# A change to a kernel

A Trainium2 kernel in raw Bass for eight cores. Each change is traced through the code before it is run; then its result is given, and at the end why.

## The inputs

From the reference program:

~~~python
kernel_name = 'mk_seq_postln_d1_jaxref_1024_2b0b7f'
~~~

The reference program's inputs, by name, type and shape, before any split over the cores:

~~~text
L0_attn_x: float32 [4, 4096, 1024]
L0_attn_W_in: float32 [1024, 3072]
L0_attn_b_in: float32 [3072]
L0_attn_k0: float32 [1, 1024, 128]
L0_attn_k1: float32 [1, 1024, 128]
L0_attn_gamma: float32 [1024]
L0_attn_beta: float32 [1024]
L0_attn_W_out: float32 [1024, 1024]
L0_attn_b_out: float32 [1024]
L0_ffn_norm1_w: float32 [1024]
L0_ffn_w1: float32 [4096, 1024]
L0_ffn_act_scale: float32 [1]
L0_ffn_act_bias: float32 [1]
L0_ffn_norm2_w: float32 [4096]
L0_ffn_w2: float32 [1024, 4096]
~~~

## The kernel

This version passes the check below. Parts that the changes do not touch are left out, as marked.

~~~python
import numpy as np
import ml_dtypes
import concourse.bass as bass
import concourse.mybir as mybir
from concourse.bass_utils import run_bass_kernel_spmd
F32 = mybir.dt.float32
BF16 = mybir.dt.bfloat16
F16 = mybir.dt.float16
F8 = mybir.dt.float8e4
OP = mybir.AluOpType
ACT = mybir.ActivationFunctionType
AX = mybir.AxisListType.X
BFnp = ml_dtypes.bfloat16
D = 1024
OPROJ = 3072
HID = 4096
KS = 128
TILE = 128
NHALO = 2
NT = 16
NALL = NHALO + NT
NWELEM = float(HID * D)
_TRIG_NAMES = ("wf1a", "wf1b", "wf2a", "wf2b", "winv1", "nwinv1", "winv2",
               "mc", "mi", "mb")
def _phase_pair(phase_int, sgn):
    P = np.mod(phase_int, 256).astype(np.int64)
    S = np.asarray(sgn, np.float64).copy()
    quarter = (P % 64 == 0)
    v0 = np.select([P == 0, P == 64, P == 128, P == 192], [0.0, 1.0, 0.0, -1.0])
    S = np.where(quarter, S * v0, S)
    P = np.where(quarter, 64, P)
    return P.astype(np.float32), S.astype(np.float32)
def _host_consts():
    N = 256
# ... lines 35 to 37 left out
    def put(name, phase, sgn):
        P, S = _phase_pair(phase, np.broadcast_to(np.asarray(sgn, np.float64),
                                                  P0.shape))
        c["P_" + name] = P
        c["SGN_" + name] = S
# ... lines 43 to 51 left out
    fr = np.arange(128)[:, None]
# ... lines 53 to 75 left out
_CONST_SPECS = (("trig_p", [128, 1280], BF16), ("trig_s", [128, 1280], BF16),
                ("ones_sq", [128, 128], F32))
_ENGS = ("tensor", "vector", "scalar", "gpsimd", "sync")
_DMA_LANES = {"DS": 12, "DQ": 12}
_SEMS = (("T", "V", "S", "Q")
         + tuple(f"DS{i}" for i in range(_DMA_LANES["DS"]))
         + tuple(f"DQ{i}" for i in range(_DMA_LANES["DQ"])))
_INC = {"tensor": "T", "vector": "V", "scalar": "S", "gpsimd": "Q"}
class Sch:
    def __init__(self):
        self.ops = {e: [] for e in _ENGS}
        self.cnt = {s: 0 for s in _SEMS}
        self.lane = {"DS": 0, "DQ": 0}
    @staticmethod
    def _flat(toks):
        out = []
        def rec(d):
            if not d:
                return
            if isinstance(d, tuple) and len(d) == 2 and isinstance(d[0], str):
                out.append(d)
                return
            for x in d:
                rec(x)
        rec(tuple(toks))
        return tuple(out)
    def op(self, eng, fn, after=(), inc=True):
        sem = _INC[eng] if inc else None
        if sem:
            self.cnt[sem] += 1
        self.ops[eng].append((fn, self._flat(after), sem, 1))
        return (sem, self.cnt[sem]) if sem else None
    def dma(self, eng, out, in_, after=(), **kw):
        q = "DQ" if eng == "gpsimd" else "DS"
        sem = f"{q}{self.lane[q]}"
        self.lane[q] = (self.lane[q] + 1) % _DMA_LANES[q]
        after = self._flat(after)
        if self.cnt[sem] > 0:
            after = after + ((sem, self.cnt[sem]),)
        self.cnt[sem] += 16
        self.ops[eng].append((lambda e: e.dma_start(out=out, in_=in_, **kw), after, sem, 16))
        return (sem, self.cnt[sem])
    def everything(self):
        return tuple((s, v) for s, v in self.cnt.items() if v > 0)
    def replay(self, eng_name, e, sems):
        waited = {}
        for fn, after, sem, by in self.ops[eng_name]:
            need = {}
            for s, v in after:
                if waited.get(s, 0) < v:
                    waited[s] = v
                    need[s] = v
# ... lines 128 to 136 left out
    def __init__(self, nc):
        self.nc = nc
        self.base = (nc.sbuf_base + 31) // 32 * 32
        self.total = nc.sbuf_top - self.base
        self.cur = 0
    def alloc(self, name, shape, dtype):
        per_part = int(np.prod(shape[1:])) * mybir.dt.size(dtype)
        off = (self.cur + 31) // 32 * 32
        self.cur = off + per_part
        assert self.cur <= self.total, \
            f"SBUF arena overflow at {name}: {self.cur} > {self.total}"
        return self.nc.alloc_sbuf_tensor_at(name, shape, dtype,
                                            offset=self.base + off)
def build_nc():
    nc = bass.Bass("TRN2", target_bir_lowering=False)
    dram = {}
    def din(name, shape, dtype=F32):
        dram[name] = nc.dram_tensor(name, shape, dtype, kind="ExternalInput").ap()
        return dram[name]
# ... lines 156 to 163 left out
    W_out = din("W_out", [D, D])
    b_out = din("b_out", [1, D])
    nw1_r = din("nw1_r", [1, D])
    w1_t = din("w1_t", [D, HID])
    as_i = din("as_i", [1, 1])
    ab_i = din("ab_i", [1, 1])
    nw2_r = din("nw2_r", [1, HID])
# ... lines 171 to 173 left out
    out_d = nc.dram_tensor("out", [NT * TILE, D], F32, kind="ExternalOutput").ap()
    sc_xp = nc.dram_tensor("sc_xp", [NT * TILE, D], BF16, kind="Internal").ap()
    ar = Arena(nc)
    A = ar.alloc
    ones_sq = A("ones_sq", [128, 128], F32)
# ... lines 179 to 181 left out
    gamma_s = A("gamma_s", [128, 8], F32)
    beta_s = A("beta_s", [128, 8], F32)
    cc = A("cc", [128, 4], F32)
    asab = A("asab", [128, 2], F32)
# ... lines 186 to 188 left out
    nw1r = A("nw1r", [128, D], BF16)
# ... lines 190 to 192 left out
    bnst = A("bnst", [128, 24], F32)
    ss2 = A("ss2", [128, 4 * NT], F32)
    am2 = A("am2", [128, 4 * NT], F32)
    stg = [A(f"stg{i}", [128, 1024], F32) for i in range(3)]
    o_wq1 = ar.cur
    wq1 = A("wq1", [128, 8 * HID], F8)
    o_wq2 = ar.cur
    wq2a = A("wq2a", [128, 16 * D], F8)
    o_free = ar.cur
    Wg = [A(f"Wg{g}", [128, 8 * D], BF16) for g in range(3)]
    Wo = A("Wo", [128, 8 * D], BF16)
    Ktab = [[A(f"K{k}{n}", [128, D], BF16) for n in "CIB"] for k in range(2)]
    beff = [A(f"beff{g}", [128, D], BF16) for g in range(3)]
    bo = A("bo", [128, D], BF16)
    xr = [A(f"xr{i}", [128, D], F32) for i in range(4)]
    xn = [A(f"xn{i}", [128, D], BF16) for i in range(2)]
    xnT = [A(f"xnT{i}", [128, D], BF16) for i in range(3)]
    v_b = [A(f"v{i}", [128, D], BF16) for i in range(2)]
    x1_b = A("x1b", [128, D], BF16)
    x2_b = A("x2b", [128, D], BF16)
    y1 = [A(f"y1_{i}", [128, D], BF16) for i in range(2)]
    y2 = A("y2", [128, D], BF16)
    y2T = A("y2T", [128, D], BF16)
    Pb = [A(f"Pb{i}", [128, D], BF16) for i in range(4)]
    xpo = A("xpo", [128, D], BF16)
    ar.cur = o_wq1
    wst = [A(f"wst{i}", [128, D], F32) for i in range(8)]
    ar.cur = o_wq2
    stg += [A(f"stg{i}", [128, 1024], F32) for i in range(3, 7)]
    ar.cur = o_free + 8 * D * 2
    tg = [A(f"tg{i}", [128, 1280], BF16) for i in range(2)]
    tg += [A(f"tg{i}", [128, 1280], F32) for i in range(2, 5)]
    ar.cur = o_free
    wq2b = A("wq2b", [128, 16 * D], F8)
    nw2r = A("nw2r", [128, HID], BF16)
    t1 = A("t1", [128, D], F32)
    sqj = A("sqj", [128, D], BF16)
    xq1 = A("xq1", [128, D], BF16)
    xq1T = [A(f"xq1T{i}", [128, D], BF16) for i in range(2)]
    r1s = [A(f"r1s{i}", [128, D], F32) for i in range(2)]
    t2f = [A(f"t2f{i}", [128, D], F32) for i in range(4)]
    q16 = [A(f"q16{i}", [128, D], F16) for i in range(2)]
    xq2o = [A(f"xq2o{i}", [128, D], BF16) for i in range(2)]
    xq2T = [A(f"xq2T{i}", [128, D], BF16) for i in range(4)]
    xp_t = [A(f"xp{i}", [128, D], BF16) for i in range(3)]
    out_t = A("outb", [128, D], F32)
    sch = Sch()
    op, dma = sch.op, sch.dma
    from contextlib import ExitStack
    ctx = ExitStack()
    ps = [ctx.enter_context(nc.psum_tensor(f"ps{i}", [128, 1024], F32)) for i in range(4)]
    sems = {s: ctx.enter_context(nc.semaphore("sem_" + s)) for s in _SEMS}
    free = {}
    F = free.get
    turn = [0, 1, 2]
    def rot():
        i = turn.pop(0)
        turn.append(i)
        return i, F(f"ps{i}")
    def half(i, h):
        return ps[i][:, h * 512:(h + 1) * 512]
    def act(out, in_, func, after=(), **kw):
        return op("scalar", lambda e: e.activation(out, in_, func, **kw), after)
    def tt(out, a, b, o, after=()):
        return op("vector", lambda e: e.tensor_tensor(out, a, b, o), after)
    def ts(out, a, s1, s2, o0, o1=None, after=()):
        if o1 is None:
            return op("vector", lambda e: e.tensor_scalar(out, a, s1, None, o0), after)
        return op("vector", lambda e: e.tensor_scalar(out, a, s1, s2, o0, o1), after)
    def stt(out, a, s, b, o0, o1, after=()):
        return op("vector", lambda e: e.scalar_tensor_tensor(out, a, s, b, o0, o1), after)
    def table(sid, after=()):
        op("scalar", lambda e: e.add_instruction(mybir.InstLoadActFuncSet(
            name=nc.get_next_instruction_name(), act_func_set_id=sid, ins=[], outs=[])),
           after, inc=False)
# ... lines 268 to 271 left out
        if sin_set is None and ACT.Sin in fs:
# ... lines 273 to 276 left out
    MAGIC = 12582912.0
# ... lines 278 to 281 left out
    def xsrc(j):
        return x_halo[j * TILE:(j + 1) * TILE, :] if j < NHALO else \
            x_own[(j - NHALO) * TILE:(j - NHALO + 1) * TILE, :]
    tok_x, tok_ln1, tok_xn, tok_xnT, tok_xadd = {}, {}, {}, {}, {}
    tok_v, tok_x1, tok_x2, tok_y1, tok_y2, tok_y2T = {}, {}, {}, {}, {}, {}
    tok_r, tok_ln2, tok_st, out_ps = {}, {}, {}, {}
    def xload(j):
        tok_x[j] = dma("sync", xr[j % 4][:], xsrc(j), (F(f"xr{j % 4}"),))
    xload(0)
    tok_bt = dma("sync", beta_s[:], beta_t)
    tok_ones = dma("sync", ones_sq[:], dram["c_ones_sq"])
    tok_gm = dma("sync", gamma_s[:], gamma_t)
    tok_tp = dma("sync", tg[0][:], dram["c_trig_p"])
    tok_bin = [dma("sync", stg[g][0:1, :], b_in[:, g * D:(g + 1) * D]) for g in range(3)]
# ... lines 296 to 299 left out
    tok_wst = [None] * 24
    def wst_load(p, after=()):
        g, c = divmod(p, 8)
        tok_wst[p] = dma("gpsimd", wst[p % 8][:],
                         W_in[c * 128:(c + 1) * 128, g * D:(g + 1) * D], after)
# ... lines 305 to 311 left out
    tok_trig = {}
    def trig_steps():
        tP, tS, tA, tB, tC = (t[:] for t in tg)
        k = ts(tA, tP, _chi, None, OP.mult, after=(tok_tp,))
        yield
        k = stt(tB, tP, _clo, tA, OP.mult, OP.add, (k,))
        yield
        k = ts(tA, tP, 128.5, None, OP.is_gt, after=(k,))
        yield
        k = stt(tC, tA, -_thi, tB, OP.mult, OP.add, (k,))
        yield
        k = stt(tB, tA, -_tlo, tC, OP.mult, OP.add, (k,))
        table(sin_set)
        k = act(tC, tB, ACT.Sin, (k,))
        table(sqrt_set)
        yield
        yield
        tok_trig["k"] = tt(trigk[:], tg[4][:, 896:1280], tg[1][:, 896:1280], OP.mult, (k, tok_ts))
        tok_trig["f"] = tt(trig[:], tg[4][:, 0:896], tg[1][:, 0:896], OP.mult)
        yield
    wf = {n: trig[:, i * 128:(i + 1) * 128] for i, n in enumerate(_TRIG_NAMES[:7])}
    km = [trigk[:, i * 128:(i + 1) * 128] for i in range(3)]
    betab = stg[5]
    tok_bb = None
    for c in range(8):
        tok_bb = ts(betab[:, c * 128:(c + 1) * 128], ones_sq[:], beta_s[:, c:c + 1], None,
                    OP.mult, after=(tok_ones, tok_bt))
    def ln_stats(pre, j, buf, sink, after):
        o = 5 * j
        nmu, var, std, rs, nmr = (ln[pre][:, o + i:o + i + 1] for i in range(5))
        a = act(sink[:], buf[:], ACT.Identity, after, scale=-1.0 / (32.0 * D), accum_out=nmu)
        b = act(sink[:], buf[:], ACT.Square, (a,), scale=1.0 / 32.0, bias=nmu, accum_out=var)
        return act(std, var, ACT.Sqrt, (b, tok_c), bias=eps5)
    def ln_tiny(pre, j, tok):
        o = 5 * j
        nmu, var, std, rs, nmr = (ln[pre][:, o + i:o + i + 1] for i in range(5))
        a = op("vector", lambda e: e.reciprocal(rs, std), (tok,))
        return ts(nmr, nmu, rs, 32.0, OP.mult, OP.mult, (a,))
    def ln_norm(pre, j, buf, dst, tok):
        o = 5 * j
        rs, nmr = ln[pre][:, o + 3:o + 4], ln[pre][:, o + 4:o + 5]
        return act(dst[:], buf[:], ACT.Identity, (tok,), scale=rs, bias=nmr)
    def ln1_stats(j):
        t = ln_stats("1", j, xr[j % 4], xn[j % 2], (tok_x[j], F(f"xn{j % 2}")))
        tok_ln1[j] = ln_tiny("1", j, t)
    def ln1_norm(j):
        tok_xn[j] = ln_norm("1", j, xr[j % 4], xn[j % 2], tok_ln1[j])
        if j < NHALO:
            free[f"xr{j % 4}"] = tok_xn[j]
        tok_xnT[j] = dma("sync", xnT[j % 3][:].rearrange("p (j r) -> p j r", j=8), xn[j % 2][:],
                         (tok_xn[j], F(f"xnT{j % 3}")), transpose=True)
        free[f"xn{j % 2}"] = tok_xnT[j]
    tok_wg = [None] * 3
    tok_beff = [None] * 3
    def third(g, pieces):
        i, fr = 3, F("ps3")
        mm = ev = None
        for c in pieces:
            p = g * 8 + c
            for h in range(2):
                mm = op("tensor", (lambda c, p, h: lambda e: e.matmul(
                    half(i, h), betab[:, c * 128:(c + 1) * 128],
                    wst[p % 8][:, h * 512:(h + 1) * 512], start=(c == 0), stop=False,
                    skip_group_check=True))(c, p, h),
                    (tok_wst[p], tok_bb, fr if c == 0 else None), inc=(h == 1))
            ev = ts(Wg[g][:, c * D:(c + 1) * D], wst[p % 8][:], gamma_s[:, c:c + 1], None,
                    OP.mult, after=(tok_wst[p], tok_gm))
            if p + 8 < 24:
                wst_load(p + 8, (mm, ev))
            if g == 0:
                next(trig_gen, None)
        if c == 7:
            for h in range(2):
                mm = op("tensor", (lambda h: lambda e: e.matmul(
                    half(i, h), ones_sq[0:1, :], stg[g][0:1, h * 512:(h + 1) * 512],
                    start=False, stop=True, skip_group_check=True))(h),
                    (tok_bin[g], tok_ones), inc=(h == 1))
            tok_wg[g] = ev
            tok_beff[g] = op("vector", lambda e: e.tensor_copy(beff[g][:], ps[i][:]), (mm,))
            free[f"ps{i}"] = tok_beff[g]
            free[f"stg{g}"] = mm
        if g == 2 and c == 7:
            free["wst"] = (mm, ev)
            free["stg5"] = mm
    tok_K = [None, None]
    def filters(k_):
        ev = None
        for n in range(3):
            i, fr = rot()
            mm = None
            for h in range(2):
                mm = op("tensor", (lambda n, h, i: lambda e: e.matmul(
                    half(i, h), km[n], stg[3 + k_][:, h * 512:(h + 1) * 512],
                    start=True, stop=True))(n, h, i), (fr, tok_trig["k"], tok_kT[k_]), inc=(h == 1))
            ev = act(Ktab[k_][n][:], ps[i][:], ACT.Identity, (mm,))
            free[f"ps{i}"] = ev
        free[f"stg{3 + k_}"] = mm
        tok_K[k_] = ev
    def project(j, g):
        i, fr = rot()
        mm = None
# ... lines 413 to 422 left out
        return i, mm
    def proj_v(j):
        i, mm = project(j, 0)
        if j == NALL - 1:
            free["Wg0"] = mm
        dst = v_b[j % 2]
        t = tt(dst[:], ps[i][:], beff[0][:], OP.add, (mm, tok_beff[0], F(f"v{j % 2}")))
        free[f"ps{i}"] = t
        if j < NHALO:
            t = ts(dst[:], dst[:], hm_s[:, j:j + 1], None, OP.mult, after=(t, tok_hm))
        tok_v[j] = t
    def proj_gate(j, g):
        i, mm = project(j, g)
        dst = (x1_b, x2_b)[g - 1]
        t = tt(dst[:], ps[i][:], beff[g][:], OP.add, (mm, tok_beff[g], F(f"x{g}")))
        free[f"ps{i}"] = t
        (tok_x1, tok_x2)[g - 1][j] = t
    def conv_fwd(k_, prev, cur, tp, tc):
        banks = []
        for a, b in (("wf1a", "wf1b"), ("wf2a", "wf2b")):
            i, fr = rot()
            mm = None
            for h in range(2):
                s = slice(h * 512, (h + 1) * 512)
                op("tensor", (lambda a, i, h, s: lambda e: e.matmul(
                    half(i, h), wf[a], prev[:, s], start=True, stop=False))(a, i, h, s),
                    (fr, tp, tok_trig["f"]), inc=False)
                mm = op("tensor", (lambda b, i, h, s: lambda e: e.matmul(
                    half(i, h), wf[b], cur[:, s], start=False, stop=True))(b, i, h, s),
                    (tc,), inc=(h == 1))
            banks.append((i, mm))
        return banks
    def conv_prod(k_, banks):
        toks = []
        for n, (re, tab) in enumerate(((0, 0), (0, 1), (1, 1), (1, 2))):
            i, mm = banks[re]
            toks.append(tt(Pb[n][:], ps[i][:], Ktab[k_][tab][:], OP.mult,
                           (mm, tok_K[k_], F(f"Pb{n}"))))
            free[f"ps{i}"] = toks[-1]
        return toks
    def conv_inv(toks):
        i, fr = rot()
        mm = None
        for n, w in enumerate(("winv1", "winv2", "nwinv1", "winv2")):
            for h in range(2):
                s = slice(h * 512, (h + 1) * 512)
                mm = op("tensor", (lambda n, w, h, s: lambda e: e.matmul(
                    half(i, h), wf[w], Pb[n][:, s], start=(n == 0), stop=(n == 3),
                    skip_group_check=True))(n, w, h, s),
                    (fr, toks[n]), inc=(n == 3 and h == 1))
        for n in range(4):
            free[f"Pb{n}"] = mm
        return i, mm
    def gate1(j, i, mm):
        tok_y1[j] = tt(y1[j % 2][:], ps[i][:], x1_b[:], OP.mult,
                       (mm, tok_x1[j], F(f"y1_{j % 2}")))
        free[f"ps{i}"] = tok_y1[j]
        free["x1"] = tok_y1[j]
    def gate2(j, i, mm):
        tok_y2[j] = tt(y2[:], ps[i][:], x2_b[:], OP.mult, (mm, tok_x2[j], F("y2")))
        free[f"ps{i}"] = tok_y2[j]
        free["x2"] = tok_y2[j]
        tok_y2T[j] = dma("sync", y2T[:].rearrange("p (j r) -> p j r", j=8), y2[:],
                         (tok_y2[j], F("y2T")), transpose=True)
        free["y2"] = tok_y2T[j]
    def project_out(j):
        i, fr = rot()
        mm = None
        for h in range(2):
            for c in range(8):
                mm = op("tensor", (lambda h, c: lambda e: e.matmul(
                    half(i, h), y2T[:, c * 128:(c + 1) * 128],
                    Wo[:, c * D + h * 512:c * D + (h + 1) * 512],
                    start=(c == 0), stop=(c == 7)))(h, c),
                    (tok_y2T[j], tok_wo, fr) if h == 0 and c == 0 else (),
                    inc=(h == 1 and c == 7))
        free["y2T"] = mm
        out_ps[j] = (i, mm)
    def residual(j):
        i, mm = out_ps[j]
        b = xr[j % 4]
        tok_r[j] = stt(b[:], b[:], 2.0, ps[i][:], OP.mult, OP.add, (mm, tok_xadd[j]))
        free[f"ps{i}"] = tok_r[j]
    def w_piece(w, n):
        if w == 0:
            c, dc = divmod(n, 8)
            return (w1_t[dc * 128:(dc + 1) * 128, c * 1024:(c + 1) * 1024],
                    wq1[:, dc * HID + c * 1024:dc * HID + (c + 1) * 1024])
        return (w2_t[n * 128:(n + 1) * 128, :],
                (wq2a, wq2b)[n // 16][:, (n % 16) * D:(n % 16 + 1) * D])
# ... lines 513 to 521 left out
        jbuf.append(min(may, key=lambda b: max([-1] + [k for k, x in enumerate(jbuf) if x == b])))
    jnext = [None] * 128
    first = []
    seen = {}
    for k_, b_ in enumerate(jbuf):
        if b_ in seen:
# ... lines 528 to 533 left out
    tok_wqd = {}
    tok_scale = [None, None]
    njob = [0]
    def job_load(k_):
        kind, w, n = jobs[k_]
        b = jbuf[k_]
        jload[k_] = dma("gpsimd", stg[b][:], w_piece(w, n)[0], (F(f"stg{b}"),))
    tok_u = {}
    def whole(k_):
        kind, w, n = jobs[k_]
        if kind == "round" and k_ not in tok_u:
            b = stg[jbuf[k_]]
            tok_u[k_] = op("gpsimd", lambda e: e.tensor_scalar(
                b[:], b[:], wq[w][:, 1:2], MAGIC, OP.mult, OP.add), (jload[k_], tok_scale[w]))
    def work(count):
        for k_ in range(njob[0], min(128, njob[0] + count)):
            kind, w, n = jobs[k_]
            b = stg[jbuf[k_]]
            whole(k_)
            if k_ + 1 < 128:
                whole(k_ + 1)
            if kind == "sum":
                t = act(b[:], b[:], ACT.Abs, (jload[k_],), accum_out=wsum[w][:, n:n + 1])
                tok_wsum[w][n] = t
            else:
                dst = w_piece(w, n)[1]
                over = free["wst"] if w == 0 else free["Wg0"] if n >= 16 else None
                t = act(dst, b[:], ACT.Sign, (tok_u[k_], tok_c, over), bias=nmagic,
                        saturate=False)
                tok_wqd[w, n] = t
            free[f"stg{jbuf[k_]}"] = t
            if jnext[k_] is not None:
                job_load(jnext[k_])
        njob[0] = min(128, njob[0] + count)
    def mean_a(w):
        free[f"tot{w}"] = op("vector", lambda e: e.reduce_sum(
            wq[w][:, 0:1], wsum[w][:], axis=AX), tuple(tok_wsum[w]))
    def mean_b(w):
        i, fr = rot()
        mm = op("tensor", lambda e: e.matmul(ps[i][:, 0:1], ones_sq[:], wq[w][:, 0:1],
                                             start=True, stop=True), (fr, free[f"tot{w}"]))
        t = ts(wq[w][:, 2:3], ps[i][:, 0:1], 1.0 / NWELEM, 1e-5, OP.mult, OP.max, (mm,))
        free[f"ps{i}"] = t
        tok_scale[w] = op("vector", lambda e: e.reciprocal(wq[w][:, 1:2], wq[w][:, 2:3]), (t,))
    def step(i, w_a=0, w_b=0, mean=None):
        c2 = NHALO <= i - 1 < NALL
        c1 = 1 <= i < NALL
        if c2:
            f2 = conv_fwd(1, y1[(i - 2) % 2], y1[(i - 1) % 2], tok_y1[i - 2], tok_y1[i - 1])
            free[f"y1_{i % 2}"] = f2[1][1]
        if NHALO <= i - 2 < NALL:
            residual(i - 2)
        if i + 1 < NALL:
            ln1_norm(i + 1)
        if NHALO <= i - 2 < NALL:
            s2 = ln_stats("2", i - 2, xr[(i - 2) % 4], xpo, (tok_r[i - 2], F("xpo")))
        if c2:
            p2 = conv_prod(1, f2)
        if c1:
            proj_gate(i, 1)
        if mean is not None:
            mean_a(mean)
        if c2:
            g2 = conv_inv(p2)
            gate2(i - 1, *g2)
        if NHALO <= i - 2 < NALL:
            tok_ln2[i - 2] = ln_tiny("2", i - 2, s2)
        work(w_a)
        if NHALO <= i - 2 < NALL:
            j = i - 2
            t = ln_norm("2", j, xr[j % 4], xpo, tok_ln2[j])
            free[f"xr{j % 4}"] = t
            if i + 2 < NALL:
                xload(i + 2)
            tok_st[j] = dma("sync", sc_xp[(j - NHALO) * TILE:(j - NHALO + 1) * TILE, :], xpo[:],
                            (t,))
            free["xpo"] = tok_st[j]
        elif 2 <= i + 2:
            xload(i + 2)
        if c1 and i >= NHALO:
            proj_gate(i, 2)
        if c1:
            f1 = conv_fwd(0, v_b[(i - 1) % 2], v_b[i % 2], tok_v[i - 1], tok_v[i])
            free[f"v{(i + 1) % 2}"] = f1[1][1]
            p1 = conv_prod(0, f1)
        if i + 1 < NALL:
            proj_v(i + 1)
        if mean is not None:
            mean_b(mean)
        work(w_b)
        if c1:
            g1 = conv_inv(p1)
            gate1(i, *g1)
        if 0 <= i + 2 < NALL:
            ln1_stats(i + 2)
        if NHALO <= i < NALL:
            j = i
            tok_xadd[j] = op("gpsimd", (lambda j: lambda e: e.tensor_tensor(
                xr[j % 4][:], xr[j % 4][:], bo[:], OP.add))(j), (tok_xn[j], tok_boh))
        if c2:
            project_out(i - 1)
    trig_gen = trig_steps()
    table(sqrt_set)
    ln1_stats(0)
    ln1_norm(0)
    ln1_stats(1)
    third(0, range(8))
    proj_v(0)
    third(1, range(0, 4))
    step(0)
    filters(0)
    third(1, range(4, 8))
    step(1)
    tok_bo = dma("gpsimd", bo[:], b_out[0, :].partition_broadcast(128))
    tok_as = dma("sync", asab[:, 0:1], as_i[0, :].partition_broadcast(128))
    tok_ab = dma("sync", asab[:, 1:2], ab_i[0, :].partition_broadcast(128))
    filters(1)
    third(2, range(8))
    turn.append(3)
    tok_boh = ts(bo[:], bo[:], 0.5, None, OP.mult, after=(tok_bo,))
    tok_wo = tuple(dma("gpsimd", Wo[:, c * D:(c + 1) * D], W_out[c * 128:(c + 1) * 128, :])
                   for c in range(8))
    for k_ in first:
        job_load(k_)
    tok_nw1 = dma("gpsimd", nw1r[:], nw1_r[0, :].partition_broadcast(128))
    done_sum = [False, False]
    for i in range(2, NALL + 2):
        mean = None
        for w, last in ((0, 31), (1, 87)):
            if njob[0] > last and not done_sum[w]:
                mean, done_sum[w] = w, True
        if i <= 15:
            step(i, 3, 5, mean)
        elif i == 16:
            step(i, 0, 5, mean)
        elif i == 17:
            step(i, 3, 4, mean)
        else:
            step(i, 2, 2, mean)
    assert njob[0] == 128 and all(done_sum)
    over = sch.everything()
    tok_nw2 = dma("gpsimd", nw2r[:], nw2_r[0, :].partition_broadcast(128), over)
    wdone = [tuple(tok_wqd[w, n] for n in range(32)) for w in range(2)]
    def col(buf, n, t, i):
        return buf[:, n * t + i:n * t + i + 1]
    def round_to(dst, src, m_col, toks):
        h = n16[0] % 2
        n16[0] += 1
        a = ts(q16[h][:], src, m_col, 1536.0, OP.mult, OP.add, (toks, F(f"q16{h}")))
        free[f"q16{h}"] = b = ts(dst[0][:], q16[h][:], -1536.0, None, OP.add,
                                 after=(a, F(dst[1])))
        return a, b
    def scale_chain(t, pre, ss, amax, n, w, ss_tok, amax_tok):
        std, rs, c, ic, m, kk = (col(ch, 8, 2 * t + pre, i) for i in range(6))
        a = act(std, ss, ACT.Sqrt, (ss_tok, tok_c), scale=1.0 / n, bias=eps8)
        a = op("vector", lambda e: e.reciprocal(rs, std), (a,))
        cts = ts(c, amax, rs, 1e-5, OP.mult, OP.max, (a, amax_tok))
        a = op("vector", lambda e: e.reciprocal(ic, c), (cts,))
        tm = ts(m, ic, rs, 127.0, OP.mult, OP.mult, (a,))
        tk = ts(kk, c, wq[w][:, 2:3], 1.0 / 127.0, OP.mult, OP.mult)
        return {"m": m, "tm": tm, "k": kk, "tk": tk}
    U, Dn = {}, {}
    n16 = [0]
    def xp_load(t):
        U[t] = {"ld": dma("sync", xp_t[t % 3][:], sc_xp[t * TILE:(t + 1) * TILE, :],
                          (F(f"xp{t % 3}"), tok_st[t + NHALO], over if t < 3 else None))}
    def quant1(t):
        d = U[t]
        xp = xp_t[t % 3]
        ss, am = col(stat, 8, t, 0), col(stat, 8, t, 1)
        a = act(sqj[:], xp[:], ACT.Square, (d["ld"], F("sqj")), accum_out=ss)
        free["sqj"] = a
        b = tt(t1[:], xp[:], nw1r[:], OP.mult, (d["ld"], tok_nw1, F("t1")))
        c = op("vector", lambda e: e.reduce_max(am, t1[:], axis=AX, apply_absolute_value=True),
               (b,))
        d.update(scale_chain(t, 0, ss, am, D, 0, a, c))
        free["t1"], q = round_to((xq1, "xq1"), t1[:], d["m"], (d["tm"], b))
        d["xT"] = dma("sync", xq1T[t % 2][:].rearrange("p (j r) -> p j r", j=8), xq1[:],
                      (q, F(f"xq1T{t % 2}")), transpose=True)
        free["xq1"] = d["xT"]
    def up(t, c):
        i = c % 2
        d = U[t]
        mm = None
        for h in range(2):
            for dc in range(8):
                o = dc * HID + c * 1024 + h * 512
                mm = op("tensor", (lambda dc, h, o: lambda e: e.matmul(
                    half(i, h), xq1T[t % 2][:, dc * 128:(dc + 1) * 128], wq1[:, o:o + 512],
                    start=(dc == 0), stop=(dc == 7)))(dc, h, o),
                    (d["xT"], F(f"ps{i}"), wdone[0] if t == 0 and c == 0 else None)
                    if h == 0 and dc == 0 else (), inc=(h == 1 and dc == 7))
        if c == 3:
            free[f"xq1T{t % 2}"] = mm
        r = r1s[c % 2]
        free[f"ps{i}"] = a = act(r[:], ps[i][:], ACT.Relu, (mm, d["tk"]), scale=d["k"])
        a = act(r[:], r[:], ACT.Square, (a,))
        a = act(t2f[c][:], r[:], ACT.Identity, (a, tok_as, tok_ab, F(f"t2f{c}")),
                scale=asab[:, 0:1], bias=asab[:, 1:2])
        a = act(sqj[:], t2f[c][:], ACT.Square, (a, F("sqj")), accum_out=col(ss2, 4, t, c))
        free["sqj"] = a
        b = tt(t2f[c][:], t2f[c][:], nw2r[:, c * 1024:(c + 1) * 1024], OP.mult, (a, tok_nw2))
        m = op("vector", lambda e: e.reduce_max(col(am2, 4, t, c), t2f[c][:], axis=AX,
                                                apply_absolute_value=True), (b,))
        e_ = Dn.setdefault(t, {"ss": [], "t": [], "am": [], "xT": []})
        e_["ss"].append(a)
        e_["t"].append(b)
        e_["am"].append(m)
    def quant2(t):
        d = Dn[t]
        ss, am = col(stat, 8, t, 2), col(stat, 8, t, 3)
        a = op("vector", lambda e: e.reduce_sum(ss, ss2[:, 4 * t:4 * t + 4], axis=AX),
               tuple(d["ss"]))
        b = op("vector", lambda e: e.reduce_max(am, am2[:, 4 * t:4 * t + 4], axis=AX),
               tuple(d["am"]))
        d.update(scale_chain(t, 1, ss, am, HID, 1, a, b))
    def round2(t, c):
        d = Dn[t]
        o = xq2o[c % 2]
        free[f"t2f{c}"], q = round_to((o, f"xq2o{c % 2}"), t2f[c][:], d["m"], (d["tm"], d["t"][c]))
        x = dma("sync", xq2T[c][:].rearrange("p (j r) -> p j r", j=8), o[:],
                (q, F(f"xq2T{c}")), transpose=True)
        free[f"xq2o{c % 2}"] = x
        d["xT"].append(x)
    def down(t, c):
        i = 2 + t % 2
        d = Dn[t]
        mm = None
        for h in range(2):
            for q in range(8):
                n = c * 8 + q
                o = (n % 16) * D + h * 512
                mm = op("tensor", (lambda q, n, h, o: lambda e: e.matmul(
                    half(i, h), xq2T[c][:, q * 128:(q + 1) * 128],
                    (wq2a, wq2b)[n // 16][:, o:o + 512], start=(c == 0 and q == 0),
                    stop=(c == 3 and q == 7), skip_group_check=True))(q, n, h, o),
                    (d["xT"][c], F(f"ps{i}") if c == 0 else None, wdone[1] if t == 0 else None)
                    if h == 0 and q == 0 else (), inc=(h == 1 and q == 7))
        free[f"xq2T{c}"] = mm
        d["mm"] = mm
    def add_stats(t):
        d = Dn[t]
        i = 2 + t % 2
        a = stt(out_t[:], ps[i][:], d["k"], xp_t[t % 3][:], OP.mult, OP.add,
                (d["mm"], d["tk"], F("outb")))
        free[f"ps{i}"] = a
        free[f"xp{t % 3}"] = a
        bs = bnst[:, 12 * (t % 2):12 * (t % 2) + 12]
        for h in range(2):
            b = op("vector", (lambda h: lambda e: e.bn_stats(
                bs[:, h * 6:(h + 1) * 6], out_t[:, h * 512:(h + 1) * 512]))(h), (a,))
        d["mv"] = op("vector", lambda e: e.bn_aggr(mv3[:, 5 * t:5 * t + 2], bs), (b,))
    def norm(t):
        mu, var, std, rs, nmr = (col(mv3, 5, t, i) for i in range(5))
        a = act(std, var, ACT.Sqrt, (Dn[t]["mv"], tok_c), bias=eps5)
        a = op("vector", lambda e: e.reciprocal(rs, std), (a,))
        a = stt(nmr, mu, -1.0, rs, OP.mult, OP.mult, (a,))
        a = act(out_t[:], out_t[:], ACT.Identity, (a,), bias=nmr, scale=rs)
        free["outb"] = dma("sync", out_d[t * TILE:(t + 1) * TILE, :], out_t[:], (a,))
    for b_ in ("sqj", "t1", "q160", "q161", "xq1", "xq1T0", "xq1T1", "t2f0", "t2f1", "t2f2", "t2f3",
               "xq2o0", "xq2o1", "xq2T0", "xq2T1", "xq2T2", "xq2T3", "outb"):
        free[b_] = over
    xp_load(0)
    quant1(0)
    for s in range(NT + 2):
        t, p, o = s, s - 1, s - 2
        if 0 <= p < NT:
            quant2(p)
            for c in range(3):
                round2(p, c)
        if 0 <= o < NT:
            add_stats(o)
        if t + 1 < NT:
            xp_load(t + 1)
        if t < NT:
            up(t, 0)
            up(t, 1)
        if 0 <= o < NT:
            norm(o)
        if 0 <= p < NT:
            down(p, 0)
            round2(p, 3)
        if t + 1 < NT:
            quant1(t + 1)
        if t < NT:
            up(t, 2)
        if 0 <= p < NT:
            down(p, 1)
        if t < NT:
            up(t, 3)
        if 0 <= p < NT:
            down(p, 2)
            down(p, 3)
    final = sch.everything()
    with nc.Block() as block:
        @block.sync
        def _(e):
            sch.replay("sync", e, sems)
            for s, v in final:
                e.wait_ge(sems[s], v)
        @block.tensor
        def _(e):
            sch.replay("tensor", e, sems)
        @block.vector
        def _(e):
            sch.replay("vector", e, sems)
        @block.scalar
        def _(e):
            sch.replay("scalar", e, sems)
        @block.gpsimd
        def _(e):
            sch.replay("gpsimd", e, sems)
    ctx.close()
    return nc
def kernel(L0_attn_x, L0_attn_W_in, L0_attn_b_in, L0_attn_k0, L0_attn_k1,
# ... lines 849 to 852 left out
    B, T, _ = x.shape
# ... lines 854 to 879 left out
    for core in range(8):
# ... lines 881 to 893 left out
    for core in range(8):
# ... lines 895 to 899 left out
~~~

## The check

Each version is built for the chip and then run in the instruction-level simulator with its race detector on. The run must end, and the outputs must be finite and agree with the reference within bounds. A version can fail by a data race, a semaphore race, a deadlock, NaN or inf, wrong values, a read of memory that it has not written, or a refusal by the build. The simulator fills memory that was never written with NaN and refuses most reads of bytes that still belong to an earlier tile.

## Change 1, to the kernel above

~~~diff
--- before.py
+++ after.py
@@ -202,6 +202,7 @@
     Wg = [A(f"Wg{g}", [128, 8 * D], BF16) for g in range(3)]
     Wo = A("Wo", [128, 8 * D], BF16)
     Ktab = [[A(f"K{k}{n}", [128, D], BF16) for n in "CIB"] for k in range(2)]
+    o_beff = ar.cur
     beff = [A(f"beff{g}", [128, D], BF16) for g in range(3)]
     bo = A("bo", [128, D], BF16)
     xr = [A(f"xr{i}", [128, D], F32) for i in range(4)]
@@ -224,17 +225,22 @@
     tg += [A(f"tg{i}", [128, 1280], F32) for i in range(2, 5)]
     ar.cur = o_free
     wq2b = A("wq2b", [128, 16 * D], F8)
-    nw2r = A("nw2r", [128, HID], BF16)
     t1 = A("t1", [128, D], F32)
     sqj = A("sqj", [128, D], BF16)
     xq1 = A("xq1", [128, D], BF16)
     xq1T = [A(f"xq1T{i}", [128, D], BF16) for i in range(2)]
+    q16 = [A(f"q16{i}", [128, D], F16) for i in range(2)]
+    assert ar.cur == o_free + 16 * D * 2
+    nw2r = A("nw2r", [128, HID], BF16)
+    xp_t = [A(f"xp{i}", [128, D], BF16) for i in range(3)]
+    xq2o = [A("xq2o0", [128, D], BF16)]
+    ar.cur = o_beff
+    t2f = [A(f"t2f{i}", [128, D], F32) for i in range(2)]
+    ar.cur = o_beff + 4 * D * 2 + 2 * D * 4
     r1s = [A(f"r1s{i}", [128, D], F32) for i in range(2)]
-    t2f = [A(f"t2f{i}", [128, D], F32) for i in range(4)]
-    q16 = [A(f"q16{i}", [128, D], F16) for i in range(2)]
-    xq2o = [A(f"xq2o{i}", [128, D], BF16) for i in range(2)]
+    t2f += [A(f"t2f{i}", [128, D], F32) for i in range(2, 4)]
+    xq2o.append(A("xq2o1", [128, D], BF16))
     xq2T = [A(f"xq2T{i}", [128, D], BF16) for i in range(4)]
-    xp_t = [A(f"xp{i}", [128, D], BF16) for i in range(3)]
     out_t = A("outb", [128, D], F32)
     sch = Sch()
     op, dma = sch.op, sch.dma
@@ -244,7 +250,7 @@
     sems = {s: ctx.enter_context(nc.semaphore("sem_" + s)) for s in _SEMS}
     free = {}
     F = free.get
-    turn = [0, 1, 2]
+    turn = [0, 1, 2, 3]
     def rot():
         i = turn.pop(0)
         turn.append(i)
@@ -331,11 +337,6 @@
         yield
     wf = {n: trig[:, i * 128:(i + 1) * 128] for i, n in enumerate(_TRIG_NAMES[:7])}
     km = [trigk[:, i * 128:(i + 1) * 128] for i in range(3)]
-    betab = stg[5]
-    tok_bb = None
-    for c in range(8):
-        tok_bb = ts(betab[:, c * 128:(c + 1) * 128], ones_sq[:], beta_s[:, c:c + 1], None,
-                    OP.mult, after=(tok_ones, tok_bt))
     def ln_stats(pre, j, buf, sink, after):
         o = 5 * j
         nmu, var, std, rs, nmr = (ln[pre][:, o + i:o + i + 1] for i in range(5))
@@ -363,36 +364,42 @@
         free[f"xn{j % 2}"] = tok_xnT[j]
     tok_wg = [None] * 3
     tok_beff = [None] * 3
-    def third(g, pieces):
-        i, fr = 3, F("ps3")
-        mm = ev = None
-        for c in pieces:
+    acc = (stg[5], stg[6], stg[5])
+    def third(g):
+        ev = t = None
+        for c in range(8):
             p = g * 8 + c
-            for h in range(2):
-                mm = op("tensor", (lambda c, p, h: lambda e: e.matmul(
-                    half(i, h), betab[:, c * 128:(c + 1) * 128],
-                    wst[p % 8][:, h * 512:(h + 1) * 512], start=(c == 0), stop=False,
-                    skip_group_check=True))(c, p, h),
-                    (tok_wst[p], tok_bb, fr if c == 0 else None), inc=(h == 1))
-            ev = ts(Wg[g][:, c * D:(c + 1) * D], wst[p % 8][:], gamma_s[:, c:c + 1], None,
-                    OP.mult, after=(tok_wst[p], tok_gm))
+            w = wst[p % 8]
+            ev = act(Wg[g][:, c * D:(c + 1) * D], w[:], ACT.Identity, (tok_wst[p], tok_gm, F("tg")),
+                     scale=gamma_s[:, c:c + 1])
+            if c == 0:
+                t = ts(acc[g][:], w[:], beta_s[:, 0:1], None, OP.mult,
+                       after=(tok_wst[p], tok_bt, free.get(f"acc{g}")))
+            else:
+                t = stt(acc[g][:], w[:], beta_s[:, c:c + 1], acc[g][:], OP.mult, OP.add,
+                        (tok_wst[p], t))
             if p + 8 < 24:
-                wst_load(p + 8, (mm, ev))
+                wst_load(p + 8, (ev, t))
             if g == 0:
                 next(trig_gen, None)
-        if c == 7:
-            for h in range(2):
-                mm = op("tensor", (lambda h: lambda e: e.matmul(
-                    half(i, h), ones_sq[0:1, :], stg[g][0:1, h * 512:(h + 1) * 512],
-                    start=False, stop=True, skip_group_check=True))(h),
-                    (tok_bin[g], tok_ones), inc=(h == 1))
-            tok_wg[g] = ev
-            tok_beff[g] = op("vector", lambda e: e.tensor_copy(beff[g][:], ps[i][:]), (mm,))
-            free[f"ps{i}"] = tok_beff[g]
-            free[f"stg{g}"] = mm
-        if g == 2 and c == 7:
-            free["wst"] = (mm, ev)
-            free["stg5"] = mm
+        i, fr = rot()
+        mm = None
+        for h in range(2):
+            op("tensor", (lambda h: lambda e: e.matmul(
+                half(i, h), ones_sq[:], acc[g][:, h * 512:(h + 1) * 512], start=True, stop=False,
+                skip_group_check=True))(h), (fr, t, tok_ones), inc=False)
+            mm = op("tensor", (lambda h: lambda e: e.matmul(
+                half(i, h), ones_sq[0:1, :], stg[g][0:1, h * 512:(h + 1) * 512],
+                start=False, stop=True, skip_group_check=True))(h), (tok_bin[g],), inc=(h == 1))
+        tok_wg[g] = ev
+        tok_beff[g] = act(beff[g][:], ps[i][:], ACT.Identity, (mm,))
+        free[f"ps{i}"] = tok_beff[g]
+        free[f"stg{g}"] = mm
+        if g == 0:
+            free["acc2"] = mm
+        if g == 2:
+            free["wst"] = (ev, t)
+            free["stg5"] = free["stg6"] = mm
     tok_K = [None, None]
     def filters(k_):
         ev = None
@@ -437,6 +444,8 @@
         t = tt(dst[:], ps[i][:], beff[g][:], OP.add, (mm, tok_beff[g], F(f"x{g}")))
         free[f"ps{i}"] = t
         (tok_x1, tok_x2)[g - 1][j] = t
+        if j == NALL - 1:
+            seam(g, mm, t)
     def conv_fwd(k_, prev, cur, tp, tc):
         banks = []
         for a, b in (("wf1a", "wf1b"), ("wf2a", "wf2b")):
@@ -575,105 +584,8 @@
         t = ts(wq[w][:, 2:3], ps[i][:, 0:1], 1.0 / NWELEM, 1e-5, OP.mult, OP.max, (mm,))
         free[f"ps{i}"] = t
         tok_scale[w] = op("vector", lambda e: e.reciprocal(wq[w][:, 1:2], wq[w][:, 2:3]), (t,))
-    def step(i, w_a=0, w_b=0, mean=None):
-        c2 = NHALO <= i - 1 < NALL
-        c1 = 1 <= i < NALL
-        if c2:
-            f2 = conv_fwd(1, y1[(i - 2) % 2], y1[(i - 1) % 2], tok_y1[i - 2], tok_y1[i - 1])
-            free[f"y1_{i % 2}"] = f2[1][1]
-        if NHALO <= i - 2 < NALL:
-            residual(i - 2)
-        if i + 1 < NALL:
-            ln1_norm(i + 1)
-        if NHALO <= i - 2 < NALL:
-            s2 = ln_stats("2", i - 2, xr[(i - 2) % 4], xpo, (tok_r[i - 2], F("xpo")))
-        if c2:
-            p2 = conv_prod(1, f2)
-        if c1:
-            proj_gate(i, 1)
-        if mean is not None:
-            mean_a(mean)
-        if c2:
-            g2 = conv_inv(p2)
-            gate2(i - 1, *g2)
-        if NHALO <= i - 2 < NALL:
-            tok_ln2[i - 2] = ln_tiny("2", i - 2, s2)
-        work(w_a)
-        if NHALO <= i - 2 < NALL:
-            j = i - 2
-            t = ln_norm("2", j, xr[j % 4], xpo, tok_ln2[j])
-            free[f"xr{j % 4}"] = t
-            if i + 2 < NALL:
-                xload(i + 2)
-            tok_st[j] = dma("sync", sc_xp[(j - NHALO) * TILE:(j - NHALO + 1) * TILE, :], xpo[:],
-                            (t,))
-            free["xpo"] = tok_st[j]
-        elif 2 <= i + 2:
-            xload(i + 2)
-        if c1 and i >= NHALO:
-            proj_gate(i, 2)
-        if c1:
-            f1 = conv_fwd(0, v_b[(i - 1) % 2], v_b[i % 2], tok_v[i - 1], tok_v[i])
-            free[f"v{(i + 1) % 2}"] = f1[1][1]
-            p1 = conv_prod(0, f1)
-        if i + 1 < NALL:
-            proj_v(i + 1)
-        if mean is not None:
-            mean_b(mean)
-        work(w_b)
-        if c1:
-            g1 = conv_inv(p1)
-            gate1(i, *g1)
-        if 0 <= i + 2 < NALL:
-            ln1_stats(i + 2)
-        if NHALO <= i < NALL:
-            j = i
-            tok_xadd[j] = op("gpsimd", (lambda j: lambda e: e.tensor_tensor(
-                xr[j % 4][:], xr[j % 4][:], bo[:], OP.add))(j), (tok_xn[j], tok_boh))
-        if c2:
-            project_out(i - 1)
-    trig_gen = trig_steps()
-    table(sqrt_set)
-    ln1_stats(0)
-    ln1_norm(0)
-    ln1_stats(1)
-    third(0, range(8))
-    proj_v(0)
-    third(1, range(0, 4))
-    step(0)
-    filters(0)
-    third(1, range(4, 8))
-    step(1)
-    tok_bo = dma("gpsimd", bo[:], b_out[0, :].partition_broadcast(128))
-    tok_as = dma("sync", asab[:, 0:1], as_i[0, :].partition_broadcast(128))
-    tok_ab = dma("sync", asab[:, 1:2], ab_i[0, :].partition_broadcast(128))
-    filters(1)
-    third(2, range(8))
-    turn.append(3)
-    tok_boh = ts(bo[:], bo[:], 0.5, None, OP.mult, after=(tok_bo,))
-    tok_wo = tuple(dma("gpsimd", Wo[:, c * D:(c + 1) * D], W_out[c * 128:(c + 1) * 128, :])
-                   for c in range(8))
-    for k_ in first:
-        job_load(k_)
-    tok_nw1 = dma("gpsimd", nw1r[:], nw1_r[0, :].partition_broadcast(128))
-    done_sum = [False, False]
-    for i in range(2, NALL + 2):
-        mean = None
-        for w, last in ((0, 31), (1, 87)):
-            if njob[0] > last and not done_sum[w]:
-                mean, done_sum[w] = w, True
-        if i <= 15:
-            step(i, 3, 5, mean)
-        elif i == 16:
-            step(i, 0, 5, mean)
-        elif i == 17:
-            step(i, 3, 4, mean)
-        else:
-            step(i, 2, 2, mean)
-    assert njob[0] == 128 and all(done_sum)
-    over = sch.everything()
-    tok_nw2 = dma("gpsimd", nw2r[:], nw2_r[0, :].partition_broadcast(128), over)
-    wdone = [tuple(tok_wqd[w, n] for n in range(32)) for w in range(2)]
+    def wdone(w):
+        return tuple(tok_wqd[w, n] for n in range(32))
     def col(buf, n, t, i):
         return buf[:, n * t + i:n * t + i + 1]
     def round_to(dst, src, m_col, toks):
@@ -692,11 +604,12 @@
         tm = ts(m, ic, rs, 127.0, OP.mult, OP.mult, (a,))
         tk = ts(kk, c, wq[w][:, 2:3], 1.0 / 127.0, OP.mult, OP.mult)
         return {"m": m, "tm": tm, "k": kk, "tk": tk}
+    tok_nw2 = []
     U, Dn = {}, {}
     n16 = [0]
     def xp_load(t):
         U[t] = {"ld": dma("sync", xp_t[t % 3][:], sc_xp[t * TILE:(t + 1) * TILE, :],
-                          (F(f"xp{t % 3}"), tok_st[t + NHALO], over if t < 3 else None))}
+                          (F(f"xp{t % 3}"), tok_st[t + NHALO]))}
     def quant1(t):
         d = U[t]
         xp = xp_t[t % 3]
@@ -711,8 +624,7 @@
         d["xT"] = dma("sync", xq1T[t % 2][:].rearrange("p (j r) -> p j r", j=8), xq1[:],
                       (q, F(f"xq1T{t % 2}")), transpose=True)
         free["xq1"] = d["xT"]
-    def up(t, c):
-        i = c % 2
+    def up(t, c, i):
         d = U[t]
         mm = None
         for h in range(2):
@@ -721,18 +633,19 @@
                 mm = op("tensor", (lambda dc, h, o: lambda e: e.matmul(
                     half(i, h), xq1T[t % 2][:, dc * 128:(dc + 1) * 128], wq1[:, o:o + 512],
                     start=(dc == 0), stop=(dc == 7)))(dc, h, o),
-                    (d["xT"], F(f"ps{i}"), wdone[0] if t == 0 and c == 0 else None)
+                    (d["xT"], F(f"ps{i}"), wdone(0) if t == 0 and c == 0 else None)
                     if h == 0 and dc == 0 else (), inc=(h == 1 and dc == 7))
         if c == 3:
             free[f"xq1T{t % 2}"] = mm
         r = r1s[c % 2]
-        free[f"ps{i}"] = a = act(r[:], ps[i][:], ACT.Relu, (mm, d["tk"]), scale=d["k"])
+        free[f"ps{i}"] = a = act(r[:], ps[i][:], ACT.Relu, (mm, d["tk"], F(f"r1s{c % 2}")),
+                                 scale=d["k"])
         a = act(r[:], r[:], ACT.Square, (a,))
         a = act(t2f[c][:], r[:], ACT.Identity, (a, tok_as, tok_ab, F(f"t2f{c}")),
                 scale=asab[:, 0:1], bias=asab[:, 1:2])
         a = act(sqj[:], t2f[c][:], ACT.Square, (a, F("sqj")), accum_out=col(ss2, 4, t, c))
         free["sqj"] = a
-        b = tt(t2f[c][:], t2f[c][:], nw2r[:, c * 1024:(c + 1) * 1024], OP.mult, (a, tok_nw2))
+        b = tt(t2f[c][:], t2f[c][:], nw2r[:, c * 1024:(c + 1) * 1024], OP.mult, (a, tok_nw2[0]))
         m = op("vector", lambda e: e.reduce_max(col(am2, 4, t, c), t2f[c][:], axis=AX,
                                                 apply_absolute_value=True), (b,))
         e_ = Dn.setdefault(t, {"ss": [], "t": [], "am": [], "xT": []})
@@ -767,7 +680,7 @@
                     half(i, h), xq2T[c][:, q * 128:(q + 1) * 128],
                     (wq2a, wq2b)[n // 16][:, o:o + 512], start=(c == 0 and q == 0),
                     stop=(c == 3 and q == 7), skip_group_check=True))(q, n, h, o),
-                    (d["xT"][c], F(f"ps{i}") if c == 0 else None, wdone[1] if t == 0 else None)
+                    (d["xT"][c], F(f"ps{i}") if c == 0 else None, wdone(1) if t == 0 else None)
                     if h == 0 and q == 0 else (), inc=(h == 1 and q == 7))
         free[f"xq2T{c}"] = mm
         d["mm"] = mm
@@ -790,12 +703,129 @@
         a = stt(nmr, mu, -1.0, rs, OP.mult, OP.mult, (a,))
         a = act(out_t[:], out_t[:], ACT.Identity, (a,), bias=nmr, scale=rs)
         free["outb"] = dma("sync", out_d[t * TILE:(t + 1) * TILE, :], out_t[:], (a,))
-    for b_ in ("sqj", "t1", "q160", "q161", "xq1", "xq1T0", "xq1T1", "t2f0", "t2f1", "t2f2", "t2f3",
-               "xq2o0", "xq2o1", "xq2T0", "xq2T1", "xq2T2", "xq2T3", "outb"):
-        free[b_] = over
-    xp_load(0)
-    quant1(0)
-    for s in range(NT + 2):
+    def seam(g, mm, t):
+        for b in (("t1", "sqj", "xq1", "xq1T0", "xq1T1", "q160", "q161") if g == 1 else
+                  ("nw2r", "xp0", "xp1", "xp2", "xq2o0")):
+            free[b] = mm
+        if g == 1:
+            free["r1s0"], free["r1s1"] = F("xr2"), F("xr3")
+        else:
+            tok_nw2.append(dma("gpsimd", nw2r[:], nw2_r[0, :].partition_broadcast(128), (mm,)))
+            free["t2f0"] = free["t2f1"] = (t, tok_xadd[NALL - 1])
+            free["t2f2"] = (F("xn0"), F("xn1"))
+            free["t2f3"] = (F("xnT0"), F("xnT1"))
+            free["xq2o1"] = F("xnT2")
+    def step(i, w_a=0, w_b=0, mean=None):
+        c2 = NHALO <= i - 1 < NALL
+        c1 = 1 <= i < NALL
+        if c2:
+            f2 = conv_fwd(1, y1[(i - 2) % 2], y1[(i - 1) % 2], tok_y1[i - 2], tok_y1[i - 1])
+            free[f"y1_{i % 2}"] = f2[1][1]
+        if NHALO <= i - 2 < NALL:
+            residual(i - 2)
+        if i + 1 < NALL:
+            ln1_norm(i + 1)
+        if NHALO <= i - 2 < NALL:
+            s2 = ln_stats("2", i - 2, xr[(i - 2) % 4], xpo, (tok_r[i - 2], F("xpo")))
+        if c2:
+            p2 = conv_prod(1, f2)
+        if c1:
+            proj_gate(i, 1)
+        if mean is not None:
+            mean_a(mean)
+        if i == NALL:
+            up(0, 1, rot()[0])
+            quant1(1)
+        if c2:
+            g2 = conv_inv(p2)
+            gate2(i - 1, *g2)
+        if NHALO <= i - 2 < NALL:
+            tok_ln2[i - 2] = ln_tiny("2", i - 2, s2)
+        work(w_a)
+        if i == NALL - 1:
+            xp_load(0)
+            xp_load(1)
+            quant1(0)
+        if i == NALL:
+            up(0, 2, rot()[0])
+            up(0, 3, rot()[0])
+        if NHALO <= i - 2 < NALL:
+            j = i - 2
+            t = ln_norm("2", j, xr[j % 4], xpo, tok_ln2[j])
+            free[f"xr{j % 4}"] = t
+            if i + 2 < NALL:
+                xload(i + 2)
+            tok_st[j] = dma("sync", sc_xp[(j - NHALO) * TILE:(j - NHALO + 1) * TILE, :], xpo[:],
+                            (t,))
+            free["xpo"] = tok_st[j]
+        elif 2 <= i + 2:
+            xload(i + 2)
+        if c1 and i >= NHALO:
+            proj_gate(i, 2)
+        if c1:
+            f1 = conv_fwd(0, v_b[(i - 1) % 2], v_b[i % 2], tok_v[i - 1], tok_v[i])
+            free[f"v{(i + 1) % 2}"] = free["v"] = f1[1][1]
+            p1 = conv_prod(0, f1)
+        if i + 1 < NALL:
+            proj_v(i + 1)
+        elif i == NALL - 1:
+            up(0, 0, rot()[0])
+        if mean is not None:
+            mean_b(mean)
+        work(w_b)
+        if c1:
+            g1 = conv_inv(p1)
+            gate1(i, *g1)
+        if 0 <= i + 2 < NALL:
+            ln1_stats(i + 2)
+        for j in ((2, 3) if i == 2 else (i + 1,) if 2 < i + 1 < NALL and i > 2 else ()):
+            tok_xadd[j] = op("gpsimd", (lambda j: lambda e: e.tensor_tensor(
+                xr[j % 4][:], xr[j % 4][:], bo[:], OP.add))(j), (tok_xn[j], tok_boh))
+        if c2:
+            project_out(i - 1)
+    trig_gen = trig_steps()
+    table(sqrt_set)
+    ln1_stats(0)
+    ln1_norm(0)
+    ln1_stats(1)
+    third(0)
+    free["tg"] = tok_trig["f"]
+    filters(0)
+    filters(1)
+    proj_v(0)
+    third(1)
+    step(0)
+    step(1)
+    tok_bo = dma("gpsimd", bo[:], b_out[0, :].partition_broadcast(128))
+    tok_as = dma("sync", asab[:, 0:1], as_i[0, :].partition_broadcast(128))
+    tok_ab = dma("sync", asab[:, 1:2], ab_i[0, :].partition_broadcast(128))
+    third(2)
+    tok_boh = ts(bo[:], bo[:], 0.5, None, OP.mult, after=(tok_bo,))
+    tok_wo = tuple(dma("gpsimd", Wo[:, c * D:(c + 1) * D], W_out[c * 128:(c + 1) * 128, :])
+                   for c in range(8))
+    for k_ in first:
+        job_load(k_)
+    tok_nw1 = dma("gpsimd", nw1r[:], nw1_r[0, :].partition_broadcast(128))
+    done_sum = [False, False]
+    for i in range(2, NALL + 2):
+        mean = None
+        for w, last in ((0, 31), (1, 87)):
+            if njob[0] > last and not done_sum[w]:
+                mean, done_sum[w] = w, True
+        if i <= 15:
+            step(i, 3, 5, mean)
+        elif i == 16:
+            step(i, 0, 8, mean)
+        elif i == 17:
+            step(i, 4, 4, mean)
+        else:
+            step(i, 0, 0, mean)
+    assert njob[0] == 128 and all(done_sum)
+    for c in range(2):
+        free[f"xq2T{c}"] = free["v"]
+    free["xq2T2"], free["xq2T3"] = free["x1"], free["x2"]
+    free["outb"] = (F("y1_0"), F("y1_1"))
+    for s in range(1, NT + 2):
         t, p, o = s, s - 1, s - 2
         if 0 <= p < NT:
             quant2(p)
@@ -806,8 +836,8 @@
         if t + 1 < NT:
             xp_load(t + 1)
         if t < NT:
-            up(t, 0)
-            up(t, 1)
+            up(t, 0, 0)
+            up(t, 1, 1)
         if 0 <= o < NT:
             norm(o)
         if 0 <= p < NT:
@@ -816,11 +846,11 @@
         if t + 1 < NT:
             quant1(t + 1)
         if t < NT:
-            up(t, 2)
+            up(t, 2, 0)
         if 0 <= p < NT:
             down(p, 1)
         if t < NT:
-            up(t, 3)
+            up(t, 3, 1)
         if 0 <= p < NT:
             down(p, 2)
             down(p, 3)
~~~

### Trace

1. Hunks in the diff's order.
 - Arena: adds `o_beff` and moves the second-phase buffers (t1, sqj, xq1, xq1T, q16, nw2r, xp_t, xq2o, t2f, r1s, xq2T, outb) over first-phase ones.
 - `turn` starts as [0, 1, 2, 3], so ps3 joins the rotation.
 - `betab` goes. `third(g)` now scales Wg on ScalarE, accumulates into acc = stg5/stg6/stg5 on VectorE, and sums over partitions with one ones_sq matmul per half.
 - `proj_gate` calls `seam(g, mm, t)` at j = 17.
 - `wdone` becomes a function. `tok_nw2` becomes a list. `over` leaves `xp_load`. `up` takes a bank and waits `F("r1s…")`.
 - `seam` sets the free tokens. `step` gains first tiles of phase two at i = 17 and 18 and moves the gpsimd add one step earlier.
 - Setup order and job counts change. The final loop starts at s = 1.

2. Layout, in KiB from `o_free` (aligned, because wq1 and wq2a are multiples of 32 bytes).
 - Old: Wg0 0-16, Wg1 16-32, Wg2 32-48, Wo 48-64, K 64-76, beff 76-82, bo 82-84, xr0..3 84-100, xn 100-104, xnT 104-110, v 110-114, x1b 114-116, x2b 116-118, y1 118-122.
 - New: wq2b 0-16, t1 16-20, sqj 20-22, xq1 22-24, xq1T 24-28, q16 28-32. The assert wants 32 and gets 32.
 - Then nw2r 32-40, xp0 40-42, xp1 42-44, xp2 44-46, xq2o0 46-48, all inside Wg2.
 - t2f0/1 are 76-84 (beff, bo); r1s 92-100 (xr2, xr3); t2f2 is xn; t2f3 is xnT0/1; xq2o1 is xnT2; xq2T is v, x1b, x2b; outb is y1.
 - No total grows, so space closes.

3. Is tg (16-36 KiB) still read when ScalarE writes Wg1 and Wg2? The generator reaches `tok_trig["f"]` on its seventh `next`, and `third(0)` makes eight. `free["tg"] = tok_trig["f"]` then precedes `third(1)`, whose act waits `F("tg")`. `third(0)` writes only Wg0, which is clear of tg. Closed by that assignment.

4. Does `third` keep its operands ordered?
 - wst reload p+8 waits `(ev, t)`, which are both readers.
 - Each stt waits the previous `t`.
 - acc2 reuses stg5 and waits `free["acc2"] = mm` of g = 0.
 - The matmul waits `(fr, t, tok_ones)`. Each half is its own 2 KiB bank, with one start and one stop in order.
 - The sum over 128 partitions of beta·W lands on every row, as with betab before.
 - ScalarE may read PSUM and write bf16 to SBUF.
 - `free["stg6"]` is set before `first` jobs load. Closes.

5. Does the rotation hand out a bank whose free token is not yet traced? In step i, conv_fwd takes two banks while project_out's bank from step i-1 is pending until `residual`. That is three of four. conv_prod frees its two before proj_gate rotates, and `up`, gate1 and gate2 free at once. Closes.

6. The moved add: i = 2 covers j = 2 and 3; i = 3 covers 4; i = 16 covers 17; i = 17 gives none. `tok_xn[i+1]` comes from `ln1_norm(i + 1)` in the same step, and `residual(j)` runs at step j+2. All of 2..17 are covered and read after being set.

7. First phase-two accesses, step i = 17, in trace order:
 - `proj_gate(17, 1)` calls `seam(1, …)`, which frees t1, sqj, xq1, xq1T0, xq1T1, q160 and q161 with the last Wg1 matmul.
 - conv_inv and gate2(16), then `work(4)`.
 - `if i == NALL - 1: xp_load(0); xp_load(1); quant1(0)`.
 - ln_norm(15) and its store.
 - `proj_gate(i, 2)`, which calls `seam(2, …)`, and only there does `free["xp0"]` receive `mm`.
 - conv_fwd, conv_prod, then `up(0, 0, …)`.

8. So what does `xp_load(0)` wait for? Its list is `(F(f"xp{t % 3}"), tok_st[t + NHALO])`. `F` is `free.get`, evaluated at the call. At that moment no line has set "xp0": the old loop did not list it and `seam(1)` does not name it. The value is None. The old `over` term was removed in this same change. The wait left is `tok_st[2]`, set at step 4, plus the reuse wait on its DS lane.

9. Which bytes does it write, and who still reads them? xp0 is 40-42 KiB, that is Wg2 columns 4·D..5·D (c = 4), and xp1 is c = 5. `project(17, 2)` has yet to be traced. Its body is partly left out, but it is the projection with the third weight group: Wg2 is written only for it, and `seam(2)` itself uses its `mm` as the release of these bytes. The DMA therefore lands on weights that the last gate projection needs.

10. Could another chain order the two?
 - On the sync queue the load follows the y2T transpose of tile 16, which waits `tok_y2[16]`, so it comes after conv_inv on TensorE. The matmuls of `project(17, 2)` come after that same conv_inv on TensorE. Both sit behind one point and neither behind the other.
 - The projection's bank is the one four rotations earlier (conv_fwd two, proj_gate one, conv_inv one, then this). It is released by conv_prod on VectorE, which precedes `quant1(0)`, so TensorE does not wait for the load through it.
 - xnT and tok_wg are older.
 - The DS lane wait points to an earlier DMA.
 The Trainium skill's DMA page gives ordering only through a completion semaphore, and none connects these. A DMA write and matmul reads of the same SBUF bytes are unordered. Were the load always first, the gate for tile 17 would still use x data as weights.

11. Remaining overlays, briefly.
 - nw2r's DMA waits `(mm,)` inside `seam(2)`: correct.
 - t2f0/1 wait `(t, tok_xadd[17])`, set at step 16: correct.
 - `free["r1s1"] = F("xr3")` is taken in `seam(1)`, before ln_norm(15) frees xr3, so the token is old (tile 11). The first write of r1s1 is ScalarE's Relu in `up(0, 1)` at step 18; before it ScalarE's ln_stats(16) waits `F("xpo")`, which is the store of tile 15, and that store waits ln_norm(15), so this is ordered through those waits.
 - xq2T0/1 wait `free["v"]`. outb waits y1_0, whose step-18 token covers reads of both y1 tiles.
 - Jobs total 14·8 + 8 + 8 = 128. The job order is left out, so whether every w = 0 rounding precedes `wdone(0)` at job 124 cannot be read here.

12. Weighing. The trigonometric overlay, the acc reuse and the bank rotation close. The fault is in step 8: `xp_load(0)` and `xp_load(1)` are traced before `seam(2)` sets their release, so they write Wg2 unordered with `project(17, 2)`. The missing order holds on every schedule and a race detector sees it before outputs are compared; wrong values would only follow. The forecast is a data race on SBUF.

Verdict before the run: it fails with a data race (chance of passing: 4 in 100).

### Result

The version failed with a data race.

~~~text
RaceCondition: Single-core race (core 0)
WRITE(xp0_131) without proper synchronization with prior op READ(Wg2_71) which is PE instruction #1551, but this WRITE is only synchronized with PE instructions through #1546. The current op is SDMA packets on HWDGE queue of SP (qSPDynamicHW) engines 0,1,2,3,4,5,6,7,8,9,10,11,12,13,14,15 (#77 on engine 0).
Prior Instruction I-2190 :  PE Matmult out=[dt.float32@ps0_set:[[1024, 128], [1, 512]]] in=[dt.bfloat16@Wg2_71_set+4096:[[8192, 128], [1, 512]], dt.bfloat16@xnT2_91_set+512:[[1024, 128], [1, 128]]] start_tensor_calc=False stop_tensor_calc=False tile_size=(128, 128) tile_position=(0, 0) 
Current Instruction I-290 :  SP DMACopy wait:S[sem_DS5]>=96 out=[dt.bfloat16@xp0_131_set:[[1024, 128], [1, 1024]]] in=[dt.bfloat16@sc_xp_set:[[1024, 128], [1, 1024]]] queue=qSPDynamicHW mode=Copy oob_is_err=True cce_op=AluOpType.bypass single_packet=False ant_dge_precooked=True  update:S[sem_DS5]+=16
~~~

## Trying a fix

Steps 7 to 9 of the trace found it: xp0_131 is written with no release, while PE #1551 still reads Wg2_71+4096, the c = 4 block, against xnT2_91+512 (tile 17). The PE order reaches only #1546, and sem_DS5>=96 is the lane's own reuse wait. Both loads must be traced after seam(2).

~~~diff
--- before.py
+++ after.py
@@ -743,8 +743,4 @@
             tok_ln2[i - 2] = ln_tiny("2", i - 2, s2)
         work(w_a)
-        if i == NALL - 1:
-            xp_load(0)
-            xp_load(1)
-            quant1(0)
         if i == NALL:
             up(0, 2, rot()[0])
@@ -763,4 +759,8 @@
         if c1 and i >= NHALO:
             proj_gate(i, 2)
+        if i == NALL - 1:
+            xp_load(0)
+            xp_load(1)
+            quant1(0)
         if c1:
             f1 = conv_fwd(0, v_b[(i - 1) % 2], v_b[i % 2], tok_v[i - 1], tok_v[i])
~~~

Both loads now read the xp0 and xp1 tokens that seam(2) has set, so each waits for the last Wg2 matmul. quant1(0) still precedes up(0, 0), and every token names an earlier operation, so no cycle arises. No space, bank or job count changes. The remaining risk is a second overlay fault that the first hid, for instance r1s1 over xr3 or buffers whose release rests on the left-out body of project; the printed chains close. Chance of passing: 85 in 100.

The patched version passed the check.

The pass confirms that reading `F("xp0")` and `F("xp1")` after `seam(2)` closes the fault; it was not run on a chip. The patch cures it. It gives up the overlap of both loads and `quant1(0)` with `proj_gate(17, 2)`. That both loads must be traced after `seam(2)` holds for this layout, with xp0 and xp1 on Wg2 bytes. The forecast's remark on `project` concerns left-out lines.

## Why change 1 failed

A write over reused bytes must be ordered after their last reader. For this DMA that takes a wait in the issuing queue on TensorE's count, or on work that has itself waited for that count. The rule comes from the code and the message, and the DMA page of the Trainium skill says that the DMA engines wait on no semaphore: the issuing sequencer waits before it dispatches.

In the first kernel `over if t < 3 else None` protected these loads: it held every count issued before phase two.

On a chip, weights could be overwritten before the matmul reads them.

The trace in hindsight. The forecast was right. Steps 7 and 8 decided it and hold. Recounted: xp0 at 40-42 KiB, the generator's `tok_trig["f"]` on the seventh `next`, 14·8 + 8 + 8 = 128 jobs, 124 done at `wdone(0)`. Step 9 rested on the partly left-out `project`, and the message confirms it. Step 11's open job order is settled as far as building goes: the patched version keeps those lines and built. No second fault showed; the older xr3 token that step 11 closed remains in the patched version.

To carry over. When a global barrier is replaced by per-buffer release tokens read at call time, check in trace order that each token is set before the first call that reads it, and that the old bytes' last reader has been traced by then. Where a token is older than that reader, another chain must order the write after it, as ln_stats(16)'s wait for the store of tile 15 does for r1s1.
